# A change to a kernel

A Trainium2 kernel in raw Bass. Each change is traced through the code before it is run; then its result is given, and at the end why.

## The inputs

From the reference program:

~~~python
kernel_name = 'mk_macaron_d4_jaxref_r8_a52e1c'
~~~

The reference program's inputs, by name, type and shape:

~~~text
L0_attn_x: float32 [8, 256, 128]
L0_attn_w_qkv: float32 [128, 384]
L0_attn_w_out: float32 [128, 128]
L0_ffn_wqkv: float32 [2, 128, 1536]
L0_ffn_q_scale: float32 [2, 64]
L0_ffn_k_scale: float32 [2, 64]
L0_ffn_wo: float32 [2, 512, 128]
L0_ffn_ln_g: float32 [2, 128]
L0_ffn_ln_b: float32 [2, 128]
L0_ffn_w1: float32 [2, 128, 682]
L0_ffn_b1: float32 [2, 682]
L0_ffn_w2: float32 [2, 341, 128]
L0_ffn_b2: float32 [2, 128]
L1_attn_w_qkv: float32 [128, 384]
L1_attn_b_qkv: float32 [384]
L1_attn_w_out: float32 [128, 128]
L1_attn_b_out: float32 [128]
L1_ffn_W_fc: float32 [512, 128]
L1_ffn_W_proj: float32 [128, 512]
L2_attn_random_phases: float32 [128]
L2_attn_W_mag: float32 [128, 128]
L2_attn_b_mag: float32 [128]
L2_attn_W_q: float32 [128, 128]
L2_attn_b_q: float32 [128]
L2_attn_ln_g: float32 [512]
L2_attn_ln_b: float32 [512]
L2_attn_W1: float32 [256, 512]
L2_attn_b1: float32 [256]
L2_attn_W2: float32 [128, 256]
L2_attn_b2: float32 [128]
L2_ffn_W: float32 [128, 128]
L2_ffn_b: float32 [128]
L2_ffn_V_r: float32 [128, 32]
L2_ffn_C: float32 [128, 32]
L3_attn_gamma: float32 [128]
L3_attn_w_qkva: float32 [384, 128]
L3_ffn_ln1_g: float32 [128]
L3_ffn_ln1_b: float32 [128]
L3_ffn_ln2_g: float32 [128]
L3_ffn_ln2_b: float32 [128]
L3_ffn_mha_wq: float32 [2, 128, 16, 8]
L3_ffn_mha_bq: float32 [2, 16, 8]
L3_ffn_mha_wk: float32 [2, 128, 16, 8]
L3_ffn_mha_bk: float32 [2, 16, 8]
L3_ffn_mha_wv: float32 [2, 128, 16, 8]
L3_ffn_mha_bv: float32 [2, 16, 8]
L3_ffn_mha_wo: float32 [2, 16, 8, 128]
L3_ffn_mha_bo: float32 [2, 128]
L3_ffn_mha_rw: float32 [128, 2]
L3_ffn_mha_rb: float32 [2]
L3_ffn_ffn_rw: float32 [128, 8]
L3_ffn_ffn_rb: float32 [8]
L3_ffn_fw1: float32 [8, 128, 256]
L3_ffn_fw2: float32 [8, 256, 128]
~~~

## The kernel

This version passes the check below. Parts that the changes do not touch are left out, as marked.

~~~python
from contextlib import ExitStack
import numpy as np
import concourse.bass as bass
from concourse import mybir
F32 = mybir.dt.float32
BF16 = mybir.dt.bfloat16
U32 = mybir.dt.uint32
ALU = mybir.AluOpType
ACT = mybir.ActivationFunctionType
AXX = mybir.AxisListType.X
P = 128
BATCH, SEQ = 8, 256
TOKENS = BATCH * SEQ
CHUNK = 512
NCHUNK = TOKENS // CHUNK
PER = CHUNK // SEQ
BANK = 512
BANKS = 8
MASKED = -3.0e38
# ... lines 20 to 24 left out
HEADS, KD = 16, P // 16
# ... lines 26 to 28 left out
    at, out = 0, {}
# ... lines 30 to 47 left out
PARTS, STACKS = 3, 4
SLOTS = ((0, 2), (1, 1), (2, 0), (0, 1), (1, 0), (0, 0))
# ... lines 50 to 64 left out
        self.sem, self.base = sem, base
# ... lines 66 to 69 left out
        self.eng, self.sem, self.n = eng, sem, 0
    def did(self, inst):
        inst.then_inc(self.sem, 1)
        self.n += 1
    def wait_ge(self):
        self.eng.wait_ge(self.sem, self.n)
class Arena:
    def __init__(self, whole, columns):
        self.whole, self.columns, self.used = whole, columns, 0
    def take(self, columns, rows=P):
        at = self.used
# ... lines 81 to 83 left out
    def take_bf16(self, columns, rows=P):
        return self.take((columns + 1) // 2, rows).bitcast(BF16)
def seqs(ap, n=PER):
    return ap.rearrange("p (b s) -> p b s", b=n)
def table(ap, n=PER):
    return ap.unsqueeze(1).to_broadcast([ap.shape[0], n, SEQ])
def chunk(c):
    return slice(c * CHUNK, (c + 1) * CHUNK)
# ... lines 92 to 107 left out
        self.ps = ctx.enter_context(nc.psum_tensor("ps", [P, BANKS, BANK], F32))
# ... lines 109 to 115 left out
        self.mask_q, self.mask_k = self.masks_b[:, 0:3 * P], self.masks_b[:, 3 * P:6 * P]
# ... lines 117 to 119 left out
    def sbuf(self, name, shape, dtype=F32):
# ... lines 121 to 133 left out
        at, n = CONST[name]
# ... lines 135 to 138 left out
        at, n = W[group][name]
        return self.wt[group][:, at:at + n]
    def mm(self, o, lhsT, rhs, start=True, stop=True):
        return self.nc.tensor.matmul(o, lhsT, rhs, start=start, stop=stop, skip_group_check=True)
# ... lines 143 to 145 left out
        self.arena = k.arena()
    def sig(self, name, per):
        return self.k.flag(name, per)
    def wait_ge(self, eng, flag, n):
        if n > 0:
            eng.wait_ge(flag.sem, flag.at(n))
# ... lines 152 to 155 left out
    def vector(self, eng, ch):
        pass
# ... lines 158 to 161 left out
class Norm(Stage):
    def __init__(self, k, src, dst, eps, sq, sd, scale=None, shift=None):
        super().__init__(k, "norm")
        self.src, self.dst, self.eps, self.sq, self.sd, self.scale, self.shift = src, dst, eps, sq, sd, scale, shift
# ... lines 166 to 168 left out
    def sig(self, name, per):
        return self.k.flag(f"norm_{name}", per)
    def wait_done(self, eng, c):
        self.wait_ge(eng, self.done, c + 1)
    def tensor(self, eng, src_ready=None):
        k, ps = self.k, self.k.ps
        for c in range(NCHUNK + 1):
            if c < NCHUNK:
                if src_ready is not None:
                    src_ready(eng, c)
                k.mm(ps[:, 2 * c, :], k.K("center"), self.src[:, chunk(c)]).then_inc(self.centered.sem, 1)
            if c > 0:
                self.wait_ge(eng, self.squared, c)
                k.mm(ps[:, 2 * c - 1, :], k.K("mean"), self.sq[:, chunk(c - 1)]).then_inc(self.summed.sem, 1)
    def scalar(self, eng):
        k, ps, S = self.k, self.k.ps, self.k.nc.scalar
        S.preload_act_table_set("natural_log_exp_and_others")
        for c in range(NCHUNK + 1):
# ... lines 187 to 189 left out
            if c > 0:
                sd = self.sd[:, chunk(c - 1)]
                self.wait_ge(eng, self.summed, c)
# ... lines 193 to 199 stand in the diff
            d = self.dst[:, chunk(c)]
            if self.scale is None:
                h = V.tensor_tensor(d, ps[:, 2 * c, :], self.sd[:, chunk(c)], ALU.mult)
            else:
                ch.did(V.scalar_tensor_tensor(d, ps[:, 2 * c, :], k.C(self.scale), self.sd[:, chunk(c)], ALU.mult, ALU.mult))
# ... lines 205 to 210 stand in the diff
    dv, sv = seqs(dst[64:P, cs]), seqs(src[64:P, cs])
    V.memset(dv[:, :, 0:1], 0.0)
    return V.tensor_copy(dv[:, :, 1:SEQ], sv[:, :, 0:SEQ - 1])
# ... lines 214 to 216 left out
        self.norm = Norm(k, k.X, k.X0, "eps5", self.arena.take(TOKENS), self.arena.take(TOKENS))
# ... lines 218 to 221 left out
    def vector(self, eng, ch):
        self.norm.vector(eng, ch)
class L0Attend(Stage):
    GROUPS, BLOCKS, TILES = 2 * BATCH, 8, 4
    def __init__(self, k, l):
# ... lines 227 to 229 left out
        self.H = [a.take(CHUNK) for _ in range(2)]
        self.tabs = [a.take(2 * SEQ).rearrange("p (t s) -> p t s", t=2) for _ in range(4)]
        self.y = [a.take(self.BLOCKS * CHUNK).rearrange("p (i s) -> p i s", i=self.BLOCKS) for _ in range(2)]
        self.prod = [a.take(2 * CHUNK).rearrange("p (t s) -> p t s", t=2) for _ in range(3)]
        self.sq = [a.take(CHUNK) for _ in range(self.BLOCKS)]
# ... lines 235 to 241 left out
        self.mx, self.negm, self.total, self.rinv = ([a.take(8) for _ in range(2)] for _ in range(4))
# ... lines 243 to 250 left out
        self.scored, self.topped, self.weighed, self.o_copied = (self.sig(n, G) for n in ("scored", "topped", "weighed", "o_copied"))
        self.exped, self.inverted, self.scaled, self.turned, self.turn_copied = (
            self.sig(n, 2 * G) for n in ("exped", "inverted", "scaled", "turned", "turn_copied"))
# ... lines 254 to 266 left out
    def bank(self, G, at):
# ... lines 268 to 275 left out
    def project(self, eng, G, second):
# ... lines 277 to 284 left out
        k.mm(k.ps[:, self.bank(G, 1 + second), :], k.wp(self.w, "qkv")[:, i * P:(i + 1) * P], self.H[c % 2]).then_inc(self.projected.sem, 1)
    def value(self, eng, G):
        k, v = self.k, self.value_at(G)
        c, at = v // self.TILES, v % self.TILES * P
        self.read(eng, 2 * (G + 4) + 1)
        self.wait_ge(eng, self.v_copied, v - 1)
        k.mm(k.ps[:, self.bank(G, 0), :], self.H[c % 2][:, at:at + P], k.wp(self.w, "qkv")[:, 2 * INNER:3 * INNER]).then_inc(self.valued.sem, 1)
# ... lines 292 to 299 left out
    def score(self, eng, G):
        k, ps, mm = self.k, self.k.ps, self.k.mm
        b, g, at = G // 2, G % 2, G // 2 % PER * SEQ
# ... lines 303 to 305 left out
        self.wait_ge(eng, self.exped, 2 * G)
        for j in range(4):
            mm(ps[:, j, 0:SEQ], k.ident_b[:], k.local, stop=False)
        for half in range(2):
            for j in range(4):
                rows = slice(32 * j, 32 * j + 32)
                mm(ps[:, j, 0:P], y[rows, 2 * g + half, at:at + P], y[rows, 4 + 2 * g + half, at:at + P], start=False, stop=half == 1)
        for half in range(2):
            for w in range(2):
                q0 = at + P + w * WINDOW
                for j in range(4):
                    rows = slice(32 * j, 32 * j + 32)
# ... lines 318 to 320 left out
    def keys(self, y, w):
# ... lines 322 to 335 left out
    def weigh(self, eng, G):
        k, mm = self.k, self.k.mm
# ... lines 338 to 341 left out
        for p in range(2):
            pt = self.probT[(2 * G + p) % 4]
# ... lines 344 to 355 left out
        k, ps = self.k, self.k.ps
# ... lines 357 to 397 left out
    def exps(self, eng, G, p):
        k, S = self.k, self.k.nc.scalar
        b, g = G // 2, G % 2
        rn = self.rn[b // PER % 2]
        if p == 0:
            self.wait_ge(eng, self.topped, G + 1)
        self.wait_ge(eng, self.turned, 2 * (G - 2) + p + 1)
        for j in (2 * p, 2 * p + 1):
            for t in range(2):
                at = 2 * j + t
                o = S.activation(self.prob[G % 2][:, j, t, :], k.ps[:, j, t * P:(t + 1) * P], ACT.Exp, bias=self.negm[G % 2][:, at:at + 1],
                                 scale=rn[:, 2 * (b % PER) + t, 4 * g + j:4 * g + j + 1], accum_out=self.total[G % 2][:, at:at + 1])
        o.then_inc(self.exped.sem, 1)
    def square(self, eng, G, second):
# ... lines 412 to 417 left out
        self.k.nc.scalar.activation(self.sq[i], self.k.ps[:, self.bank(G, 1 + second), :], ACT.Square).then_inc(self.squared.sem, 1)
    def shift_low(self, eng, c):
        self.wait_ge(eng, self.valued, self.TILES * (c - 1))
        shift_scalar(self.k.nc.scalar, self.k.X0[:, chunk(c)], self.H[c % 2], slice(0, CHUNK)).then_inc(self.low_shifted.sem, 1)
    def scalar(self, eng, ch):
        k, ps, S = self.k, self.k.ps, self.k.nc.scalar
        S.preload_act_table_set("natural_log_exp_and_others")
        self.shift_low(eng, 0)
        for G in self.steps():
# ... lines 427 to 432 left out
            if c is not None:
# ... lines 434 to 437 left out
                S.activation(rn, rn, ACT.Exp, scale=-0.5).then_inc(self.rooted.sem, 1)
# ... lines 439 to 459 left out
    def value_copy(self, eng, G):
# ... lines 461 to 464 left out
        self.k.nc.vector.tensor_copy(self.va[b % 3][:, 2 * (v % 2), :], self.k.ps[:, self.bank(G, 0), :]).then_inc(self.v_copied.sem, 1)
# ... lines 466 to 469 left out
    def invert(self, eng, ch, q):
        G, at = q // 2, q % 2 * 4
        self.wait_ge(eng, self.exped, q + 1)
# ... lines 473 to 476 left out
        V = self.k.nc.vector
        V.memset(dv[:, :, 0:1], 0.0)
        V.tensor_copy(dv[:, :, 1:SEQ], sv[:, :, 0:SEQ - 1]).then_inc(self.high_shifted.sem, 1)
    def vector(self, eng, ch):
        k, ps, V, l = self.k, self.k.ps, self.k.nc.vector, self.l
# ... lines 482 to 490 left out
        for G in self.steps():
            c = self.normed_at(G)
            if self.live(G):
# ... lines 494 to 498 left out
                V.scalar_tensor_tensor(self.negm[G % 2].rearrange("p (j t) -> p j t", t=2), self.mx[G % 2].rearrange("p (j t) -> p j t", t=2), -1.0, rq,
                                       ALU.mult, ALU.mult).then_inc(self.topped.sem, 1)
# ... lines 501 to 505 left out
            if c is not None:
                rows = ps[:, 7, :].rearrange("p (x m d) -> p x m d", x=4, m=4)[:, :, :, 0:4]
                self.wait_ge(eng, self.columned, c + 1)
                V.tensor_scalar(self.norms2.rearrange("p x (m d) -> p x m d", m=4), rows, 1e-24, None, ALU.max).then_inc(self.clamped.sem, 1)
# ... lines 510 to 533 left out
        V, rn, s, t = self.k.nc.vector, self.rn[c % 2], self.norms2, self.trial
# ... lines 535 to 555 left out
    def scale(self, eng, q):
# ... lines 557 to 593 left out
        self.norm = Norm(k, self.H2, self.N2, "eps5", a.take(TOKENS), a.take(TOKENS), f"L0_lg{l}", f"L0_lb{l}")
# ... lines 595 to 600 left out
        k, ps, mm = self.k, self.k.ps, self.k.mm
# ... lines 602 to 624 left out
        k, ps, S = self.k, self.k.ps, self.k.nc.scalar
# ... lines 626 to 635 left out
    def vector(self, eng, ch):
        k, ps, V = self.k, self.k.ps, self.k.nc.vector
        for c in range(NCHUNK):
            shift_vector(V, k.X0, self.H2, chunk(c)).then_inc(self.high_shifted.sem, 1)
        self.norm.vector(eng, ch)
        for u in range(3 * NCHUNK + 2):
            c, j = u // 3, u % 3
            if c < NCHUNK:
                at, n = HID_BLOCKS[j]
                self.wait_ge(eng, self.down, c - 1)
                self.wait_ge(eng, self.gelued, u + 1)
                V.scalar_tensor_tensor(self.hh[c % 2][0:n, j * CHUNK:(j + 1) * CHUNK], ps[0:n, 2 * (u % 2), :],
                                       k.C(f"L0_b1{self.l}_{j}")[0:n, :], self.g[u % 2][0:n, :], ALU.add, ALU.mult).then_inc(self.gated.sem, 1)
            c = (u - 4) // 3
            if c >= 0 and j == 1:
                cs = chunk(c)
                self.wait_ge(eng, self.down, c + 1)
                x = V.scalar_tensor_tensor(k.X0[:, cs], ps[:, 4 + c % 2, :], k.C(f"L0_b2{self.l}"), k.X0[:, cs], ALU.add, ALU.add)
                x.then_inc(self.added.sem, 1)
                if self.last:
                    self.wait_ge(eng, self.added, c + 1)
                    V.scalar_tensor_tensor(k.X[:, cs], k.X0[:, cs], 0.5, k.X[:, cs], ALU.mult, ALU.add)
class L0Scan(Stage):
# ... lines 659 to 662 left out
        self.norm = Norm(k, k.X, self.h, "eps5", a.take(TOKENS), a.take(TOKENS))
# ... lines 664 to 666 left out
        self.keys, self.values, self.queries = (self.sig(n, NCHUNK) for n in ("keys", "values", "queries"))
# ... lines 668 to 670 left out
    def tensor(self, eng, ch):
        k, ps, mm = self.k, self.k.ps, self.k.mm
# ... lines 673 to 681 left out
        for n in range(NCHUNK + 1):
# ... lines 683 to 688 left out
            if n < NCHUNK:
# ... lines 690 to 692 left out
                self.project(1, n).then_inc(self.keys.sem, 1)
# ... lines 694 to 704 left out
    def scalar(self, eng, ch):
        k, ps, S = self.k, self.k.ps, self.k.nc.scalar
# ... lines 707 to 710 left out
        for c in range(NCHUNK):
            self.wait_ge(eng, self.keys, c + 1)
            S.activation(self.k1[:, chunk(c)], ps[:, 0, :], ACT.Copy).then_inc(self.copied.sem, 1)
            S.activation(self.t2[:, chunk(c)], ps[:, 1, :], ACT.Copy).then_inc(self.copied.sem, 1)
    def vector(self, eng, ch):
        k, ps, V = self.k, self.k.ps, self.k.nc.vector
        self.norm.vector(eng, ch)
        ch.did(V.memset(self.keep, 1.0))
        ch.wait_ge()
        ch.did(V.memset(seqs(self.keep, BATCH)[:, :, 0:1], 0.0))
        for n in range(NCHUNK + 1):
            c = n - 1
            if c >= 0:
                k1, t2, cum = self.k1[:, chunk(c)], self.t2[:, chunk(c)], self.cum[:, chunk(c)]
                self.wait_ge(eng, self.added, c + 1)
                ch.wait_ge()
                ch.did(V.tensor_tensor_scan(cum, self.keep[:, chunk(c)], self.kv[:, chunk(c)], 0.0, ALU.mult, ALU.add))
                ch.wait_ge()
                self.wait_ge(eng, self.queries, c + 1)
                V.tensor_tensor(k1, cum, ps[:, 4, :], ALU.mult).then_inc(self.weighed.sem, 1)
                V.tensor_tensor(t2, cum, ps[:, 5, :], ALU.mult).then_inc(self.weighed.sem, 1)
            if n < NCHUNK:
                k1, t2 = self.k1[:, chunk(n)], self.t2[:, chunk(n)]
                self.wait_ge(eng, self.copied, 2 * n + 2)
                self.wait_ge(eng, self.values, n + 1)
                V.tensor_tensor(k1, k1, ps[:, 2, :], ALU.mult).then_inc(self.keyed.sem, 1)
                V.tensor_tensor(t2, t2, ps[:, 3, :], ALU.mult).then_inc(self.keyed.sem, 1)
            if c >= 0:
                X = k.X[:, chunk(c)]
                self.wait_ge(eng, self.out, c + 1)
                V.tensor_tensor(X, X, ps[:, 6 + c % 2, :], ALU.add).then_inc(self.done.sem, 1)
# ... lines 742 to 746 left out
class Spike(Stage):
# ... lines 748 to 751 left out
        self.norm = Norm(k, k.X, self.h, "eps5", a.take(TOKENS), a.take(TOKENS))
# ... lines 753 to 756 left out
    def tensor(self, eng, ch):
        k, ps, mm = self.k, self.k.ps, self.k.mm
# ... lines 759 to 761 left out
        for c in range(NCHUNK):
# ... lines 763 to 769 left out
            for j in range(4):
                self.wait_ge(eng, self.squared, 4 * c + j + 1)
                m = mm(ps[:, ob, :], k.wp("L1f", "projT")[:, j * P:(j + 1) * P], self.relu[c % 2][:, j * CHUNK:(j + 1) * CHUNK], start=j == 0, stop=j == 3)
            m.then_inc(self.down.sem, 1)
    def scalar(self, eng, ch):
        k, ps, S = self.k, self.k.ps, self.k.nc.scalar
        self.norm.scalar(eng)
        for c in range(NCHUNK):
            self.wait_ge(eng, self.down, c - 1)
            for j in range(4):
                r = self.relu[c % 2][:, j * CHUNK:(j + 1) * CHUNK]
# ... lines 781 to 786 left out
    def vector(self, eng, ch):
        k, V = self.k, self.k.nc.vector
        self.norm.vector(eng, ch)
        for c in range(NCHUNK):
            cs = chunk(c)
            y, mem, u, acc = self.y[:, cs], self.mem[:, cs], self.u[:, cs], self.acc[:, cs]
            self.wait_ge(eng, self.copied, c + 1)
            ch.did(V.tensor_scalar(mem, y, -1.0, None, ALU.mult))
            ch.wait_ge()
            V.tensor_scalar(acc, mem, -1.0, None, ALU.is_lt)
            for _ in range(SPIKE_STEPS - 1):
                ch.did(V.scalar_tensor_tensor(u, mem, BETA, y, ALU.mult, ALU.subtract))
                ch.wait_ge()
                ch.did(V.scalar_tensor_tensor(mem, mem, -1.0, u, ALU.is_lt, ALU.add))
                ch.wait_ge()
                ch.did(V.scalar_tensor_tensor(acc, mem, -1.0, acc, ALU.is_lt, ALU.add))
            ch.wait_ge()
            V.scalar_tensor_tensor(k.X[:, cs], acc, 0.5 / SPIKE_STEPS, k.X[:, cs], ALU.mult, ALU.add)
class SmallHeads(Stage):
    PAIRS, QUADS, LAG = HEADS // 2, HEADS // 4, 25
    STACKS, ROWS = STACKS, KD * len(SLOTS)
    def __init__(self, k, name, group, tag, members, causal):
        super().__init__(k, name)
        a = self.arena
        self.group, self.tag, self.members, self.units, self.causal = group, tag, members, BATCH * members, causal
        self.h = a.take(TOKENS)
        self.whole = [a.take(TOKENS) for _ in range(self.STACKS)]
        self.buffer2 = self.whole[2:4]
        self.stacks = [t.bitcast(BF16).rearrange("p (x g s) -> p x g s", x=2, g=self.PAIRS) for t in self.whole]
        self.q, self.kk = [t[:, 0] for t in self.stacks], [t[:, 1] for t in self.stacks]
# ... lines 817 to 823 stand in the diff
        self.mx_parts = [a.take_bf16(2 * PARTS * HEADS).rearrange("p (x a g) -> p x a g", x=4, a=PARTS) for _ in range(2)]
        self.mx_rows = [a.take_bf16(SEQ, PARTS * HEADS) for _ in range(2)]
        self.pt = [a.take(2 * BANK).rearrange("p (h c) -> p h c", h=2) for _ in range(4)]
        self.raw = a.take(BANK)
        self.rinv = a.take(2 * HEADS).rearrange("p (a j) -> p a j", j=2)
        self.ctx = a.take(2 * P)
        self.ctxT = [a.take(SEQ) for _ in range(2)]
        self.scale = float(1.0 / np.sqrt(np.float32(KD)))
        self.n1 = P if causal else SEQ
        U, H = self.units, HEADS
        self.cleared, self.opened = self.sig("cleared", 1), self.sig("opened", 1)
        self.projected, self.biased, self.low = (self.sig(n, U) for n in ("projected", "biased", "low"))
# ... lines 836 to 842 stand in the diff
        self.summed, self.added = self.sig("summed", BATCH), self.sig("added", BATCH)
        self.loads = 2 * len(RUNS)
        turns = [(U + self.STACKS - 1 - i) // self.STACKS for i in range(self.STACKS)]
# ... lines 846 to 848 left out
    def steps(self):
        for s in range(-2 * HEADS, HEADS * (self.units + 2) + 12):
            yield s, s // HEADS, s % HEADS
    def pair_at(self, s):
        g = (s - self.LAG) // 2
        return g if s % 2 and 0 <= g < self.PAIRS * self.units else None
    def quad_at(self, s):
# ... lines 856 to 861 stand in the diff
        return self.is_unit(u) and u % self.members == self.members - 1
    def wait_out(self, eng, u):
        self.wait_ge(eng, self.added, (u + 1) // self.members)
    def heads_tensor(self, eng):
        k_, ps, mm, T, U = self.k, self.k.ps, self.k.mm, self.k.nc.tensor, self.units
        for s, k, i in self.steps():
            if s == 1 - 2 * HEADS:
# ... lines 869 to 882 left out
            if i == 3 and self.is_unit(u):
                self.wait_ge(eng, self.mx_split, u + 1)
                self.wait_ge(eng, self.biased, min(k + 3, U))
                self.wait_ge(eng, self.ctx_copied, k - 3)
                self.wait_out(eng, k - 4)
                for t in range(2):
                    o = mm(ps[0:PARTS * HEADS, 7, t * P:(t + 1) * P], self.mx_parts[u % 2][:, 2 * t:2 * t + 2].rearrange("p e a g -> p (e a g)"), k_.ident_b[:])
                o.then_inc(self.mx_turned.sem, 1)
            u = k - 3
            if i == 5 and self.is_unit(u):
                self.wait_ge(eng, self.raw_copied, u + 1)
                self.wait_ge(eng, self.mx_copied, min(k, U))
                self.wait_ge(eng, self.v_copied, min(k, U))
# ... lines 896 to 900 left out
            if i == 7 and self.is_unit(k):
                self.wait_ge(eng, self.biased, min(k + 3, U))
# ... lines 903 to 908 left out
            if i == 9 and self.is_unit(u):
                self.wait_ge(eng, self.scaled, u + 1)
                self.wait_ge(eng, self.v_copied, min(k + 1, U))
# ... lines 912 to 917 left out
            if self.is_unit(k):
                e, q, kk = i % 2, self.q[k % self.STACKS], self.kk[k % self.STACKS]
                rows = slice(64 * e, 64 * e + self.ROWS)
# ... lines 921 to 948 stand in the diff
                    self.wait_ge(eng, self.v_copied, u + 1)
                    self.wait_ge(eng, self.raw_copied, u)
                c, j = x // 2, x % 2
                for t, (st, cnt, at) in enumerate(((0, SEQ, 0), (SEQ - self.n1, self.n1, SEQ))):
                    for f in range(4):
                        h = 4 * x + f
                        v = self.va[u % 3][:, t * HEADS + h, (KD + 1) * (1 - j):(KD + 1) * (3 - j)]
                        o = mm(ps[32 * f:32 * f + 2 * (KD + 1), 6, c * SEQ + st:c * SEQ + st + cnt], v,
                               self.pt[(2 * w + f // 2) % 4][:, f % 2, at:at + cnt], start=j == 0 and t == 0, stop=j == 1 and t == 1)
                o.then_inc(self.weighed.sem, 1)
    def heads_scalar(self, eng):
        k_, ps, S = self.k, self.k.ps, self.k.nc.scalar
        for s, k, i in self.steps():
            if s == 1 - 2 * HEADS:
# ... lines 963 to 971 left out
            if i == 3 and self.is_unit(u):
                self.wait_ge(eng, self.mx_turned, u + 1)
                if u >= 2:
                    stacked = self.mx_stacked[(u - 2) % self.STACKS]
                    eng.wait_ge(stacked.sem, stacked.at(32 * ((u - 2) // self.STACKS + 1)))
                S.activation(self.mx_rows[u % 2], ps[0:PARTS * HEADS, 7, 0:SEQ], ACT.Copy).then_inc(self.mx_copied.sem, 1)
# ... lines 978 to 984 left out
            u = k - 3
            if i == 9 and self.is_unit(u):
                self.wait_ge(eng, self.turned_again, u + 1)
# ... lines 988 to 997 stand in the diff
                self.wait_ge(eng, self.weighed, w + 1)
                self.wait_ge(eng, self.turned, u)
                S.activation(self.raw, ps[:, 6, :], ACT.Copy).then_inc(self.raw_copied.sem, 1)
    def heads_vector(self, eng, ch):
        ps, V = self.k.ps, self.k.nc.vector
        for s, k, i in self.steps():
            if self.is_unit(k):
                self.wait_ge(eng, self.scored, s + 1)
                if i == 0:
                    self.wait_ge(eng, self.mx_split, k - 1)
                at = self.PAIRS * (i % 2) + i // 2
# ... lines 1009 to 1017 stand in the diff
                self.wait_ge(eng, self.turned, u + 1)
                rows = ps[:, 7, :].rearrange("p (a d) -> p a d", d=32)[:, :, 0:2 * (KD + 1)].rearrange("p a (j d) -> p a j d", j=2)
                ch.did(V.reciprocal(self.rinv, rows[:, :, :, KD]))
                ch.wait_ge()
                self.wait_ge(eng, self.turned_again, u)
                V.tensor_tensor(self.ctx.rearrange("p (a j d) -> p a j d", j=2, d=KD), rows[:, :, :, 0:KD],
                                self.rinv.unsqueeze(3).to_broadcast([P, HEADS, 2, KD]), ALU.mult).then_inc(self.scaled.sem, 1)
# ... lines 1025 to 1027 left out
    def heads_gpsimd(self, eng, ch):
        G, U = self.k.nc.gpsimd, self.units
        for s, k, i in self.steps():
# ... lines 1031 to 1037 stand in the diff
                mx, parts = self.mx[u % 2], self.mx_parts[u % 2]
                self.wait_ge(eng, self.topped, HEADS * (u + 1))
                self.wait_ge(eng, self.mx_turned, u - 1)
                mx = mx.rearrange("p t (e g) -> p (t e) g", e=2)
                ch.did(G.tensor_copy(parts[:, :, 0, :], mx))
                ch.wait_ge()
                ch.did(G.tensor_tensor(self.mx_rest, mx, parts[:, :, 0, :], ALU.subtract))
# ... lines 1045 to 1049 left out
            if i == 0 and self.is_unit(u):
                qk = self.qk[u % 2]
                self.wait_ge(eng, self.biased, u + 1)
                if u:
                    out = self.parts_out[(u - 1) % self.STACKS]
                    eng.wait_ge(out.sem, out.at(16 * ((u - 1) // self.STACKS + 1)))
# ... lines 1056 to 1065 left out
    def sync(self, eng):
        U = self.units
        for k in range(-2, U + 1):
            u = k - 1
            if self.is_unit(u):
                st, stacked = self.q[u % self.STACKS], self.mx_stacked[u % self.STACKS]
                self.wait_ge(eng, self.mx_copied, u + 1)
                for e in range(2):
                    row, at = 64 * e + self.ROWS, e * PARTS * self.PAIRS
                    eng.dma_start(st[row:row + PARTS], self.mx_rows[u % 2][at:at + PARTS * self.PAIRS, :]).then_inc(stacked.sem, 16)
            u = k + 2
            if self.is_unit(u):
                i, turn = u % self.STACKS, u // self.STACKS
# ... lines 1079 to 1083 left out
                eng.wait_ge(out.sem, out.at(16 * (turn + 1)))
                if u == 2:
                    self.last_norm.wait_done(eng, 3)
# ... lines 1087 to 1093 stand in the diff
                    for e in range(2):
                        row = 64 * e + KD * slot
                        pair = rows[e, 0:2 * apart].rearrange("(x r) c -> r x c", x=2)
# ... lines 1097 to 1117 left out
class L1Attend(SmallHeads):
    def __init__(self, k):
        super().__init__(k, "l1_attend", "L1a", "L1", 1, True)
        self.norm = self.last_norm = Norm(k, k.X, self.h, "eps5", *self.buffer2)
# ... lines 1122 to 1130 left out
    def vector(self, eng, ch):
        self.norm.vector(eng, ch)
        self.norm.wait_done(eng, 3)
        self.open_bank(eng)
        self.heads_vector(eng, ch)
# ... lines 1136 to 1145 left out
    def out_vector(self, b):
        X = self.k.X[:, b * SEQ:(b + 1) * SEQ]
        self.k.nc.vector.scalar_tensor_tensor(X, self.k.ps[:, 7, 0:SEQ], self.k.C("L1_bo"), X, ALU.add, ALU.add).then_inc(self.added.sem, 1)
class L2Ffn(Stage):
# ... lines 1150 to 1154 left out
        self.norm = Norm(k, k.X, self.h, "eps5", a.take(TOKENS), a.take(TOKENS))
# ... lines 1156 to 1158 left out
        k, ps, mm = self.k, self.k.ps, self.k.mm
# ... lines 1160 to 1169 left out
    def scalar(self, eng, ch):
        k, ps, S = self.k, self.k.ps, self.k.nc.scalar
# ... lines 1172 to 1176 left out
        for c in range(NCHUNK):
            self.wait_ge(eng, self.up, c + 1)
            S.activation(self.y[:, chunk(c)], ps[:, 2 * c, :], ACT.Identity, bias=self.half_b, scale=0.5).then_inc(self.copied.sem, 1)
    def vector(self, eng, ch):
        k, V = self.k, self.k.nc.vector
        self.norm.vector(eng, ch)
        for c in range(NCHUNK):
            self.wait_ge(eng, self.copied, c + 1)
            V.tensor_tensor(k.X[:, chunk(c)], k.X[:, chunk(c)], self.y[:, chunk(c)], ALU.add)
# ... lines 1186 to 1191 left out
class L2Attend(Stage):
# ... lines 1193 to 1198 left out
        self.norm = Norm(k, k.X, self.h, "eps5", *work)
# ... lines 1200 to 1203 left out
        self.wx, self.tr, self.ti, self.mr, self.mi, self.am, self.kk, self.ang, self.dev = (a.take(n) for _ in range(9))
# ... lines 1205 to 1219 left out
        k, ps, mm = self.k, self.k.ps, self.k.mm
# ... lines 1221 to 1265 left out
    def sines(self, eng, n, r, sin_out, cos_out):
        S = self.k.nc.scalar
# ... lines 1268 to 1271 left out
        S.activation(cos_out, cos_out, ACT.Sin, bias=self.quarter, scale=-1.0).then_inc(self.sined.sem, 1)
    def scalar(self, eng, ch):
        k, ps, S = self.k, self.k.ps, self.k.nc.scalar
# ... lines 1275 to 1281 left out
        for n in range(NCHUNK + 1):
            c = n - 1
            old = self.ctxb[c % 2]
            if n < NCHUNK:
                self.wait_ge(eng, self.accumulated, n + 1)
                S.activation(self.am, self.am, ACT.Ln, bias=k.C("eps8"), scale=5.0).then_inc(self.am_logged.sem, 1)
                self.wait_ge(eng, self.am_logged, n + 1)
                S.activation(self.am, self.am, ACT.Exp, scale=-0.5).then_inc(self.am_ready.sem, 1)
            if c >= 0:
# ... lines 1291 to 1296 left out
                S.activation(self.dev, ps[:, 1, :], ACT.Ln, bias=k.C("eps5"), scale=0.25).then_inc(self.dev_logged.sem, 1)
                self.wait_ge(eng, self.dev_logged, c + 1)
                S.activation(self.dev, self.dev, ACT.Exp, scale=-0.5).then_inc(self.dev_ready.sem, 1)
# ... lines 1300 to 1310 left out
        V = self.k.nc.vector
# ... lines 1312 to 1322 left out
    def phases(self, eng, ch, n):
        k, V = self.k, self.k.nc.vector
# ... lines 1325 to 1329 left out
        self.reduce(ch, self.ang, self.kk, self.ang).then_inc(self.reduced.sem, 1)
    def weights(self, eng, n):
        V, mag = self.k.nc.vector, self.mag[:, chunk(n)]
# ... lines 1333 to 1338 left out
        V, x = self.k.nc.vector, self.k.X[:, chunk(c)]
        self.wait_ge(eng, self.down, c + 1)
        V.scalar_tensor_tensor(x, self.k.ps[:, 4 + 2 * (c % 2), :], self.k.C("L2_b2"), x, ALU.add, ALU.add).then_inc(self.added.sem, 1)
    def vector(self, eng, ch):
        k, ps, V = self.k, self.k.ps, self.k.nc.vector
        TT = V.tensor_tensor
# ... lines 1345 to 1365 left out
        for n in range(NCHUNK + 1):
# ... lines 1367 to 1374 left out
            if n < NCHUNK:
# ... lines 1376 to 1384 left out
                TT(self.mi, self.mi, self.am, ALU.mult).then_inc(self.scaled.sem, 1)
# ... lines 1386 to 1394 left out
                TT(ctx[:, 3, :], ctx[:, 3, :], self.cross[1], ALU.subtract).then_inc(self.retrieved.sem, 1)
# ... lines 1396 to 1406 left out
    def gpsimd(self, eng, ch):
        G = self.k.nc.gpsimd
        self.wait_ge(eng, self.sined, 1)
        for n in range(NCHUNK):
# ... lines 1411 to 1414 left out
            G.tensor_tensor(seqs(self.ti), seqs(self.wx), table(self.sphi), ALU.mult).then_inc(self.parted.sem, 1)
# ... lines 1416 to 1418 left out
            G.tensor_tensor(seqs(ctx[:, 1, :]), seqs(hc), table(self.sphi), ALU.mult).then_inc(self.carried.sem, 1)
# ... lines 1420 to 1424 left out
class L3Scan(Stage):
# ... lines 1426 to 1430 left out
        self.norm = Norm(k, k.X, self.h, "eps5", self.sq, self.sd)
# ... lines 1432 to 1436 left out
    def tensor(self, eng, ch):
        k, ps, mm = self.k, self.k.ps, self.k.mm
        self.norm.tensor(eng)
        for c in range(NCHUNK):
            self.wait_ge(eng, self.squared, c + 1)
            mm(ps[:, 2 * c + 1, :], k.K("mean"), self.sq[:, chunk(c)]).then_inc(self.summed.sem, 1)
# ... lines 1443 to 1449 left out
    def scalar(self, eng, ch):
        k, ps, S = self.k, self.k.ps, self.k.nc.scalar
# ... lines 1452 to 1455 left out
        for c in range(NCHUNK):
# ... lines 1457 to 1460 left out
            S.activation(sd, sd, ACT.Exp, scale=-0.5).then_inc(self.rooted.sem, 1)
# ... lines 1462 to 1464 left out
    def vector(self, eng, ch):
        k, ps, V = self.k, self.k.ps, self.k.nc.vector
        if self.r == 0:
            eng.wait_ge(k.loaded["L3a"], 16)
        ch.did(V.tensor_scalar(self.wg, k.wp("L3a", "qkvaT"), k.C("gamma"), float(np.float32(np.sqrt(P))), ALU.mult, ALU.mult))
        ch.wait_ge()
        self.norm.vector(eng, ch)
        for c in range(NCHUNK):
            self.wait_ge(eng, self.summed, c + 1)
            V.tensor_scalar(self.sd[:, chunk(c)], ps[:, 2 * c + 1, :], float(P), 1e-24, ALU.mult, ALU.max).then_inc(self.clamped.sem, 1)
        for c in range(NCHUNK):
            h = self.h[:, chunk(c)]
            self.wait_ge(eng, self.rooted, c + 1)
            V.tensor_tensor(h, h, self.sd[:, chunk(c)], ALU.mult).then_inc(self.scaled.sem, 1)
        for c in range(NCHUNK):
            cs, banks = chunk(c), self.BANKS[c % 2]
            self.wait_ge(eng, self.projected, c + 1)
            self.wait_ge(eng, self.opened, c + 1)
            ch.did(V.tensor_tensor_scan(self.cum[:, cs], self.gate[:, cs], ps[:, banks[1], :], 0.0, ALU.mult, ALU.add))
            ch.wait_ge()
            V.tensor_tensor(self.q[:, cs], self.cum[:, cs], ps[:, banks[0], :], ALU.mult).then_inc(self.held.sem, 1)
            self.wait_ge(eng, self.held, c + 1)
            V.tensor_tensor(k.X[:, cs], k.X[:, cs], self.q[:, cs], ALU.add)
    def gpsimd(self, eng, ch):
        for c in range(NCHUNK):
            self.wait_ge(eng, self.gated, c + 1)
            self.k.nc.gpsimd.memset(seqs(self.gate[:, chunk(c)])[:, :, 0:1], 0.0).then_inc(self.opened.sem, 1)
class Router:
    def __init__(self, stage, n, lo, e, probs, rep, mean, small):
        self.s, self.n, self.lo, self.e, self.probs, self.rep, self.mean, self.small = stage, n, lo, e, probs, rep, mean, small
        self.meaned, self.summed, self.shifted, self.exped = (stage.sig(x, 1) for x in ("route_meaned", "route_summed", "route_shifted", "route_exped"))
    def tensor(self, eng):
# ... lines 1497 to 1500 left out
        for i in range(self.e):
            m = k.mm(k.ps[:, 7, i * BATCH:(i + 1) * BATCH], self.rep[:, i, :], self.mean)
        m.then_inc(self.summed.sem, 1)
# ... lines 1504 to 1515 stand in the diff
        s.wait_ge(eng, self.summed, 1)
        ch.did(V.tensor_tensor(v, k.ps[:, 7, 0:e * BATCH].rearrange("p (e b) -> p b e", e=e),
                               k.wp("L3m", "rb")[:, self.lo:self.lo + e].unsqueeze(1).to_broadcast([P, BATCH, e]), ALU.add))
        ch.wait_ge()
        ch.did(V.tensor_reduce(mx, v, AXX, ALU.max))
        ch.wait_ge()
        V.tensor_tensor(v, v, mx.unsqueeze(2).to_broadcast([P, BATCH, e]), ALU.subtract).then_inc(self.shifted.sem, 1)
        s.wait_ge(eng, self.exped, 1)
        ch.did(V.tensor_reduce(mx, v, AXX, ALU.add))
        ch.wait_ge()
        ch.did(V.reciprocal(mx, mx))
        ch.wait_ge()
        ch.did(V.tensor_tensor(v, v, mx.unsqueeze(2).to_broadcast([P, BATCH, e]), ALU.mult))
        ch.wait_ge()
class L3Attend(SmallHeads):
    def __init__(self, k):
# ... lines 1532 to 1535 left out
        self.norm = self.last_norm = Norm(k, k.X0, self.h, "eps6", *work, "ln1_g", "ln1_b")
        rep = self.buffer2[0][:, 0:EXPERTS * P].rearrange("p (e c) -> p e c", e=EXPERTS)
        mean, small, self.bop = (a.take(BATCH) for _ in range(3))
        self.bvp = a.take(M * BATCH)
        self.mp = k.probs[:, 0:M * BATCH]
        self.router = Router(self, self.h, 0, M, self.mp, rep, mean, small)
# ... lines 1542 to 1551 left out
    def route_tensor(self, eng):
        self.wait_ge(eng, self.biased, 1)
        self.router.tensor(eng)
# ... lines 1555 to 1557 left out
        self.heads_scalar(eng)
    def route_scalar(self, eng):
        self.router.scalar(eng)
# ... lines 1561 to 1567 stand in the diff
        ch.did(V.tensor_scalar(self.bop, mpv[:, :, 0:1].rearrange("p b e -> p (b e)"), k.C("bo0"), None, ALU.mult))
        ch.wait_ge()
        V.scalar_tensor_tensor(self.bop, mpv[:, :, 1:2].rearrange("p b e -> p (b e)"), k.C("bo1"), self.bop, ALU.mult, ALU.add)
        for m in range(M_EXPERTS):
            o = V.tensor_scalar(self.bvp.rearrange("p (b e) -> p b e", e=M_EXPERTS)[:, :, m:m + 1], mpv[:, :, m:m + 1], k.C(f"vL3_{m}"), None, ALU.mult)
        o.then_inc(self.prepared.sem, 1)
        self.open_bank(eng)
        self.heads_vector(eng, ch)
# ... lines 1576 to 1578 left out
    def values_scalar(self, u):
        return self.k.nc.scalar.activation(self.va[u % 3][:, :, KD + 1:2 * KD + 1], self.k.ps[:, 7, 0:2 * P].rearrange("p (n d) -> p n d", d=KD),
                                           ACT.Copy, scale=self.mp[:, u:u + 1])
# ... lines 1582 to 1592 left out
class L3Experts(Stage):
    def __init__(self, k):
# ... lines 1595 to 1598 left out
        self.norm = Norm(k, k.X0, self.n2, "eps6", *work, "ln2_g", "ln2_b")
        rep = work[0][:, 0:EXPERTS * P].rearrange("p (e c) -> p e c", e=EXPERTS)
        mean, self.small = (a.take(BATCH) for _ in range(2))
        self.ep = k.probs[:, 0:EXPERTS * BATCH]
        self.router = Router(self, self.n2, M_EXPERTS, EXPERTS, self.ep, rep, mean, self.small)
        self.gt, self.eq = (a.take(BATCH * EXPERTS * EXPERTS).rearrange("p (b e f) -> p b e f", b=BATCH, e=EXPERTS) for _ in range(2))
# ... lines 1605 to 1614 left out
    def tensor(self, eng, ch):
        k, ps, mm = self.k, self.k.ps, self.k.mm
        self.norm.tensor(eng)
        self.norm.wait_done(eng, 3)
        self.router.tensor(eng)
# ... lines 1620 to 1637 left out
    def scalar(self, eng, ch):
        k, ps, S = self.k, self.k.ps, self.k.nc.scalar
        self.norm.scalar(eng)
        self.router.scalar(eng)
        for n in range(TOP_K * BATCH):
            self.wait_ge(eng, self.up, n + 1)
            self.wait_ge(eng, self.down, n - 2)
            S.activation(self.hb[n % 3], ps[:, n % 4, :], ACT.Gelu).then_inc(self.gelued.sem, 1)
    def vector(self, eng, ch):
# ... lines 1647 to 1668 stand in the diff
        ch.did(V.tensor_reduce(self.small, pv, AXX, ALU.add))
        ch.wait_ge()
        ch.did(V.reciprocal(self.small, self.small))
        ch.wait_ge()
        ch.did(TT(pv, pv, self.small.unsqueeze(2).to_broadcast([P, BATCH, E]), ALU.mult))
        ch.wait_ge()
        pick = self.pick.rearrange("p (b e) -> p b e", e=E)
        for x in range(TOP_K):
            for what, result in ((k.K("expert_row").unsqueeze(1).to_broadcast([P, BATCH, E]), self.rowf), (pv, self.gates)):
                ch.did(V.scalar_tensor_tensor(pick, rv, float(x), what, ALU.is_equal, ALU.mult))
                ch.wait_ge()
                ch.did(V.tensor_reduce(result[:, x * BATCH:(x + 1) * BATCH], pick, AXX, ALU.add))
# ... lines 1681 to 1684 left out
        for n in range(N + 2):
# ... lines 1686 to 1690 left out
            if u >= 0 and u % TOP_K == TOP_K - 1:
# ... lines 1692 to 1694 left out
                TT(k.X0[:, bs], k.X0[:, bs], ps[:, 4 + b % 2, 0:SEQ], ALU.add).then_inc(self.added.sem, 1)
                self.wait_ge(eng, self.added, b + 1)
                V.scalar_tensor_tensor(k.X[:, bs], k.X0[:, bs], 0.5, k.X[:, bs], ALU.mult, ALU.add)
    def gpsimd(self, eng, ch):
        G = self.k.nc.gpsimd
        self.wait_ge(eng, self.rows_ready, 1)
        for n in range(TOP_K * BATCH):
            b, x = n // TOP_K, n % TOP_K
            rows = self.row_no[:, x * BATCH + b:x * BATCH + b + 1]
            eng.indirect_dma_start(self.chosen[n], None, self.k.ins["experts"], bass.IndirectOffsetOnAxis(ap=rows, axis=0)).then_inc(self.arrived[n].sem, 16)
# ... lines 1705 to 1713 left out
def program(nc, ins, out, stages=tuple(range(12))):
    with ExitStack() as ctx:
# ... lines 1716 to 1720 left out
        with nc.Block() as block:
            @block.sync
            def _(eng):
# ... lines 1724 to 1732 left out
                for i in range(STACKS):
                    eng.dma_start(k.scratch[i, 2 * PARTS, 0:PARTS * HEADS], k.minus[:]).then_inc(k.minus_stored, 16)
# ... lines 1735 to 1783 left out
def constants():
# ... lines 1785 to 1789 left out
    causal = np.where(j > i, MASKED, 0.0)
# ... lines 1791 to 1921 left out
~~~

## The check

Each version is built for the chip and then run in the instruction-level simulator with its race detector on. The run must end, and the outputs must be finite and agree with the reference within bounds. A version can fail by a data race, a semaphore race, a deadlock, NaN or inf, wrong values, a read of memory that it has not written, or a refusal by the build. The simulator fills memory that was never written with NaN and refuses most reads of bytes that still belong to an earlier tile.

## Change 1, to the kernel above

~~~diff
--- before.py
+++ after.py
@@ -193,7 +193,7 @@
                 S.activation(sd, ps[:, 2 * c - 1, :], ACT.Ln, bias=k.C(self.eps)).then_inc(self.logged.sem, 1)
                 self.wait_ge(eng, self.logged, c)
                 S.activation(sd, sd, ACT.Exp, scale=-0.5).then_inc(self.inverted.sem, 1)
-    def vector(self, eng, ch):
+    def vector(self, eng, ch, each=None):
         k, ps, V = self.k, self.k.ps, self.k.nc.vector
         for c in range(NCHUNK):
             self.wait_ge(eng, self.inverted, c + 1)
@@ -205,6 +205,10 @@
                 ch.wait_ge()
                 h = V.tensor_scalar(d, d, k.C(self.shift), None, ALU.add)
             h.then_inc(self.done.sem, 1)
+            if each is not None and c:
+                each(eng, ch, c - 1)
+        if each is not None:
+            each(eng, ch, NCHUNK - 1)
 def shift_scalar(S, src, dst, cs):
     return S.activation(dst[0:64, cs], src[0:64, cs], ACT.Copy)
 def shift_vector(V, src, dst, cs):
@@ -817,7 +821,7 @@
         self.qk = [a.take(2 * SEQ).rearrange("p (x s) -> p x s", x=2) for _ in range(2)]
         self.rest = a.take(2 * SEQ).rearrange("p (x s) -> p x s", x=2)
         self.parts = a.take_bf16(2 * PARTS * SEQ).rearrange("p (a s) -> p a s", a=2 * PARTS)
-        self.masked = a.take_bf16(2 * 3 * P).rearrange("p (e s) -> p e s", e=2)
+        self.masked = a.take_bf16(3 * 3 * P).rearrange("p (e s) -> p e s", e=3)
         self.va = [a.take(2 * HEADS * 3 * (KD + 1)).rearrange("p (n d) -> p n d", n=2 * HEADS) for _ in range(3)]
         self.mx = [a.take(2 * HEADS).rearrange("p (t h) -> p t h", t=2) for _ in range(2)]
         self.mx_rest = a.take(2 * HEADS).rearrange("p (x g) -> p x g", x=4)
@@ -836,7 +840,7 @@
         self.valued, self.v_copied = self.sig("valued", U), self.sig("v_copied", U)
         self.scored, self.topped = self.sig("scored", H * U), self.sig("topped", H * U)
         self.mx_split, self.mx_turned, self.mx_copied = (self.sig(n, U) for n in ("mx_split", "mx_turned", "mx_copied"))
-        self.shifted, self.exped, self.selected = (self.sig(n, self.PAIRS * U) for n in ("shifted", "exped", "selected"))
+        self.shifted, self.exped, self.selected = self.sig("shifted", H * U), self.sig("exped", H * U), self.sig("selected", self.PAIRS * U)
         self.weighed = self.sig("weighed", self.QUADS * U)
         self.raw_copied, self.turned, self.scaled, self.turned_again, self.ctx_copied = (
             self.sig(n, U) for n in ("raw_copied", "turned", "scaled", "turned_again", "ctx_copied"))
@@ -856,6 +860,10 @@
         s -= self.LAG + (7 if self.causal else 5)
         w = s // 4
         return w if s % 4 == 0 and 0 <= w < self.QUADS * self.units else None
+    def score_bank(self, s):
+        return (0, 1, 5)[s % 3]
+    def shifted_bank(self, h):
+        return 2 + h % 3
     def is_unit(self, u):
         return 0 <= u < self.units
     def ends_batch(self, u):
@@ -921,28 +929,29 @@
                 if i == 0:
                     stacked = self.stacked[k % self.STACKS]
                     eng.wait_ge(stacked.sem, stacked.at(16 * self.loads * (k // self.STACKS + 1)))
-                self.wait_ge(eng, self.topped, s - 1)
+                self.wait_ge(eng, self.topped, s - 2)
                 for t in range(2):
                     keys = SEQ if t else self.n1
-                    o = mm(ps[:, e, t * self.n1:t * self.n1 + keys], q[rows, i // 2, t * P:(t + 1) * P], kk[rows, i // 2, 0:keys])
+                    o = mm(ps[:, self.score_bank(s), t * self.n1:t * self.n1 + keys], q[rows, i // 2, t * P:(t + 1) * P], kk[rows, i // 2, 0:keys])
                 o.then_inc(self.scored.sem, 1)
             g = self.pair_at(s)
             if g is not None:
                 u, x = g // self.PAIRS, g % self.PAIRS
-                q, kk, bank = self.q[u % self.STACKS], self.kk[u % self.STACKS], 2 + 2 * (g % 2)
+                q, kk = self.q[u % self.STACKS], self.kk[u % self.STACKS]
                 if x == 0:
                     stacked = self.mx_stacked[u % self.STACKS]
                     eng.wait_ge(stacked.sem, stacked.at(32 * (u // self.STACKS + 1)))
-                self.wait_ge(eng, self.exped, g - 1)
+                self.wait_ge(eng, self.exped, 2 * g - 1)
                 for t, (st, cnt, at) in enumerate(((0, SEQ, 0), (SEQ - self.n1, self.n1, SEQ))):
                     for e in range(2):
                         rows = slice(64 * e, 64 * e + self.ROWS + PARTS)
-                        o = mm(ps[:, bank + e, at:at + cnt], kk[rows, x, t * P:(t + 1) * P], q[rows, x, st:st + cnt])
-                o.then_inc(self.shifted.sem, 1)
+                        o = mm(ps[:, self.shifted_bank(2 * g + e), at:at + cnt], kk[rows, x, t * P:(t + 1) * P], q[rows, x, st:st + cnt])
+                        if t:
+                            o.then_inc(self.shifted.sem, 1)
             w = self.quad_at(s)
             if w is not None:
                 u, x = w // self.QUADS, w % self.QUADS
-                self.wait_ge(eng, self.selected if self.causal else self.exped, 2 * w + 2)
+                self.wait_ge(eng, *((self.selected, 2 * w + 2) if self.causal else (self.exped, 4 * w + 4)))
                 if w == 0:
                     self.wait_ge(eng, self.opened, 1)
                 if x == 0:
@@ -988,10 +997,11 @@
                 self.context_scalar(eng, u)
             g = self.pair_at(s)
             if g is not None:
-                bank, both = 2 + 2 * (g % 2), SEQ + self.n1
-                self.wait_ge(eng, self.shifted, g + 1)
+                both = SEQ + self.n1
                 self.wait_ge(eng, self.weighed, (g - 4) // 2 + 1)
-                S.activation(self.pt[g % 4][:, :, 0:both], ps[:, bank:bank + 2, 0:both], ACT.Exp, scale=self.scale).then_inc(self.exped.sem, 1)
+                for e in range(2):
+                    self.wait_ge(eng, self.shifted, 2 * g + e + 1)
+                    S.activation(self.pt[g % 4][:, e, 0:both], ps[:, self.shifted_bank(2 * g + e), 0:both], ACT.Exp, scale=self.scale).then_inc(self.exped.sem, 1)
             w = self.quad_at(s)
             if w is not None and w % self.QUADS == self.QUADS - 1:
                 u = w // self.QUADS
@@ -1009,9 +1019,9 @@
                 mx = self.mx[k % 2][:, :, at:at + 1]
                 if self.causal:
                     for t, (st, end) in enumerate(((0, P), (P, 3 * P))):
-                        o = V.tensor_tensor_reduce(self.masked[:, i % 2, st:end], ps[:, i % 2, st:end], self.k.mask_q[:, st:end], 1.0, MASKED, ALU.add, ALU.max, mx[:, t])
+                        o = V.tensor_tensor_reduce(self.masked[:, s % 3, st:end], ps[:, self.score_bank(s), st:end], self.k.mask_q[:, st:end], 1.0, MASKED, ALU.add, ALU.max, mx[:, t])
                 else:
-                    o = V.tensor_reduce(mx, ps[:, i % 2, :].rearrange("p (t s) -> p t s", t=2), AXX, ALU.max)
+                    o = V.tensor_reduce(mx, ps[:, self.score_bank(s), :].rearrange("p (t s) -> p t s", t=2), AXX, ALU.max)
                 o.then_inc(self.topped.sem, 1)
             u = k - 3
             if i == 5 and self.is_unit(u):
@@ -1031,7 +1041,7 @@
             g = self.pair_at(s)
             if self.causal and g is not None:
                 pt = self.pt[g % 4][:, :, 0:3 * P].rearrange("p h (b c) -> p h b c", b=3)[:, :, 0:3:2]
-                self.wait_ge(eng, self.exped, g + 1)
+                self.wait_ge(eng, self.exped, 2 * g + 2)
                 G.affine_select(pt, pt, [[0, 2], [0, 2], [1, P]], ALU.is_ge, 0.0, base=0, channel_multiplier=-1).then_inc(self.selected.sem, 1)
             u = k - 1
             if i == 0 and self.is_unit(u):
@@ -1087,7 +1097,7 @@
                     self.wait_prepared(eng)
                 if u == 0 and self.r == 0:
                     eng.wait_ge(self.k.minus_stored, 16 * self.STACKS)
-                self.wait_ge(eng, self.shifted, self.PAIRS * (u - 3))
+                self.wait_ge(eng, self.shifted, HEADS * (u - 3))
                 rows = scratch.rearrange("a (r e g) s -> e (a r) (g s)", g=self.PAIRS, e=2)
                 to = self.stacks[i].rearrange("p x g s -> p x (g s)")
                 for slot, n, apart in RUNS:
@@ -1504,12 +1514,15 @@
     def scalar(self, eng):
         self.s.wait_ge(eng, self.shifted, 1)
         self.s.k.nc.scalar.activation(self.probs, self.probs, ACT.Exp).then_inc(self.exped.sem, 1)
+    def sum_tokens(self, eng, ch, c):
+        n = CHUNK // SEQ
+        self.s.norm.wait_done(eng, c)
+        ch.did(self.s.k.nc.vector.tensor_reduce(self.mean[:, c * n:(c + 1) * n], seqs(self.n[:, chunk(c)], n), AXX, ALU.add))
     def vector(self, eng, ch):
         s, k, V, e, mx = self.s, self.s.k, self.s.k.nc.vector, self.e, self.small
         v = self.probs.rearrange("p (b e) -> p b e", e=e)
         if s.r == 0:
             eng.wait_ge(k.loaded["L3m"], 16)
-        ch.did(V.tensor_reduce(self.mean, seqs(self.n, BATCH), AXX, ALU.add))
         ch.wait_ge()
         V.tensor_scalar(self.mean, self.mean, 1.0 / SEQ, None, ALU.mult)
         V.tensor_copy(self.rep[:, 0:e, :], k.wp("L3m", "rw")[:, self.lo:self.lo + e].unsqueeze(2).to_broadcast([P, e, P])).then_inc(self.meaned.sem, 1)
@@ -1561,7 +1574,7 @@
     def vector(self, eng, ch):
         k, V = self.k, self.k.nc.vector
         self.first.vector(eng, ch)
-        self.norm.vector(eng, ch)
+        self.norm.vector(eng, ch, self.router.sum_tokens)
         self.norm.wait_done(eng, 3)
         self.router.vector(eng, ch)
         mpv = self.mp.rearrange("p (b e) -> p b e", e=M_EXPERTS)
@@ -1647,22 +1660,20 @@
         k, ps, V = self.k, self.k.ps, self.k.nc.vector
         E, N = EXPERTS, TOP_K * BATCH
         TT = V.tensor_tensor
-        self.norm.vector(eng, ch)
+        self.norm.vector(eng, ch, self.router.sum_tokens)
         self.norm.wait_done(eng, 3)
         self.router.vector(eng, ch)
         pv, rv = self.ep.rearrange("p (b e) -> p b e", e=E), self.rank.rearrange("p (b e) -> p b e", e=E)
         earlier = k.K("earlier").rearrange("p (e f) -> p e f", e=E)
-        for b in range(BATCH):
-            mine, other = pv[:, b, :].unsqueeze(2).to_broadcast([P, E, E]), pv[:, b, :].unsqueeze(1).to_broadcast([P, E, E])
-            gt, eq = self.gt[:, b], self.eq[:, b]
-            TT(gt, other, mine, ALU.is_gt)
-            ch.did(TT(eq, other, mine, ALU.is_equal))
-            ch.wait_ge()
-            ch.did(TT(eq, eq, earlier, ALU.mult))
-            ch.wait_ge()
-            ch.did(TT(gt, gt, eq, ALU.add))
-            ch.wait_ge()
-            ch.did(V.tensor_reduce(rv[:, b, :], gt, AXX, ALU.add))
+        mine, other = pv.unsqueeze(3).to_broadcast([P, BATCH, E, E]), pv.unsqueeze(2).to_broadcast([P, BATCH, E, E])
+        TT(self.gt, other, mine, ALU.is_gt)
+        ch.did(TT(self.eq, other, mine, ALU.is_equal))
+        ch.wait_ge()
+        ch.did(TT(self.eq, self.eq, earlier.unsqueeze(1).to_broadcast([P, BATCH, E, E]), ALU.mult))
+        ch.wait_ge()
+        ch.did(TT(self.gt, self.gt, self.eq, ALU.add))
+        ch.wait_ge()
+        ch.did(V.tensor_reduce(rv, self.gt, AXX, ALU.add))
         ch.wait_ge()
         ch.did(V.scalar_tensor_tensor(self.ep, self.rank, float(TOP_K), self.ep, ALU.is_lt, ALU.mult))
         ch.wait_ge()
~~~

### Trace

**Step 1, the diff in order.**
- `Norm.vector` gains `each=None`, called with c-1 after chunk c and once more for the last chunk.
- `masked` grows from 2 to 3 slots of 384 bf16, which adds 192 fp32 columns (768 bytes).
- `shifted` and `exped` now count heads (H*U); `selected` still counts pairs.
- New `score_bank(s)` = (0,1,5)[s%3] and `shifted_bank(h)` = 2 + h%3.
- Tensor: the score wait is `topped, s - 2`, the pair wait is `exped, 2 * g - 1`, there is an increment per head, and the non-causal quad wait is `exped, 4 * w + 4`.
- Scalar: one Exp per head. Vector: the reductions read `score_bank(s)`. GpSimd: `exped, 2 * g + 2`. Sync: `shifted, HEADS * (u - 3)`.
- Router: the token sum moves to `sum_tokens`, passed as `each` in L3Attend and L3Experts.
- L3Experts: the rank loop over b becomes batched operations over [P, BATCH, E, E].

**Step 2, `each` and the `done` counts.** Could a sum read a chunk of the normed tensor too early? At c=0 nothing is called. At c=1, after the done increment for chunk 1, `sum_tokens(…,0)` waits `done` for 1; at c=3 it waits 3; the closing call with c=3 waits 4. `wait_done(eng, c)` is `c + 1`, so each call waits for exactly the chunk it reads. The vector queue has already issued that increment, so it cannot block itself. The Trainium skill's Vector engine page warns that the DRAIN does not make a same-engine read-after-write safe; here the semaphore wait supplies the order.

**Step 3, shape and consumer of the sums.** n = 512 // 256 = 2. Output `mean[:, 2c:2c+2]` is [P,2] and input `seqs(self.n[:, chunk(c)], 2)` is [P,2,256], reduced over the last axis. Four calls fill columns 0..7, which is all of BATCH. Each sum is wrapped in `ch.did`, and the retained `ch.wait_ge()` in `Router.vector` precedes `V.tensor_scalar(self.mean, …)`, so all four have completed. The removed full reduction had no other wait. `mean` is its own `a.take(BATCH)`, separate from `rep`, which lies over `buffer2[0]` or `work[0]`; writing it during the norm therefore touches no norm scratch. The source names agree too: `Router(self, self.h…)` with `Norm(k, k.X0, self.h…)`, and `self.n2` in both places in L3Experts. How stages are separated is left out, so nothing is concluded about earlier stages' bytes.

**Step 4, score banks.** Does a relaxed topped wait let a score overwrite an unread one? For s=0,1,2 the banks are 0,1,5 and the wait is skipped. At s=3 (bank 0) topped ≥ 1 means score 0 is reduced. At s=17 (bank 5) topped ≥ 15 covers score 14, the previous user of bank 5. In general the previous user is s-3 and s-2 increments cover 0..s-3. The reader uses `score_bank(s)` after `scored, s + 1`, with the same s. The carry across units works because s is global and HEADS=16 need not divide by 3.

**Step 5, `masked[:, s % 3]`.** The scratch rotates with period 3. The write at s follows `scored` s+1, which follows topped ≥ s-2, so the write at s-3 has finished. Two slots would no longer be ordered by that chain; three are. The 768 bytes are small, and the arena total cannot be formed from the printed lines.

**Step 6, bank 5 at the stage's start.** Norm puts its mean for chunk 2 into bank 2c-1 = 5 with c=3, read by the scalar Ln. Score s=2 now writes bank 5 with no topped wait. Is Ln ordered before it? The score waits `stacked` for unit 0 (the i==0 wait on the same queue), whose data starts from GpSimd's `biased, u + 1`. The line that increments `biased` is left out. Bank 1 holds the chunk-1 mean and was already taken at s=1 under that same chain, but that mean is an earlier one, so it does not prove bank 5. No printed line contradicts the order, and none fully shows it; this stays the open residue. Printed uses of banks 6 and 7 are weighing and the shared bank; none of the visible head lines puts anything else into bank 5.

**Step 7, shifted banks.** Heads 2g and 2g+1 use banks 2 + h%3. g=0: banks 2,3, no wait. g=1: heads 2,3, banks 4,2; the wait is exped ≥ 1, so head 0, bank 2's last user, is read. g=2: heads 4,5, banks 3,4; exped ≥ 3 covers heads 1 and 2. Generally heads 2g-3 and 2g-2 must be finished, and 2g-1 counts 0..2g-2. Scores use 0,1,5 and shifted uses 2,3,4, so the sets are disjoint, as bank-level ordering requires.

**Step 8, increments per head.** The matmul order is t0e0, t0e1, t1e0 (+1), t1e1 (+1). The tensor-engine page says matmuls complete in program order, so count 2g+1 means both parts of head 2g are written. Scalar waits `2 * g + e + 1` for head e and reads only that bank, while the tensor engine may still write the other. Both t parts use disjoint columns with start, so a cleared bit loses no sum.

**Step 9, converted waits.** Quad w uses pairs 2w and 2w+1, heads 4w..4w+3: exped 4w+4 is right; causal keeps selected 2w+2. GpSimd needs both heads of g: 2g+2. Sync reuses the stack of unit u-4: HEADS*(u-3) covers heads through that unit. The flag totals of H*U match two increments per pair. All printed waits on both flags are converted.

**Step 10, can the tighter pair wait deadlock?** Pair g is issued at s = 25+2g and now needs the first Exp of pair g-1, issued by scalar at s = 23+2g. That Exp needs weighed through quad (g-5)//2. For odd g, the causal quad step is 32+4w = 22+2g, already issued; non-causal is two earlier. Example g=7: pair step 39, Exp of pair 6 needs quad 1 at step 36 (its wait is (6-4)//2+1 = 2), before 39. Scalar's printed waits up to step 23+2g name tensor results of that step or earlier (`mx_turned`, `turned_again`, `weighed`). No cycle appears.

**Step 11, batched rank.** `mine` is [P,B,E,1] broadcast, `other` is [P,B,1,E] broadcast; with index (b,e,f) this gives other=pv[b,f] and mine=pv[b,e], as per b before. Are the patterns legal? The Trainium skill's DVE page gives tensor_tensor three 3-D patterns; each operand here has three free dims. The unchanged `ctx` multiply, whose `rows` has steps 32, 9 and 1, has that rank as well, which indicates that the partition is not counted. The `earlier` broadcast over b has step 0. The reduction takes [P,B,E,E] to [P,B,E]. Waits sit after eq, after eq*earlier, after gt+eq and after the reduction. The first gt lacks its own increment, but two later waited instructions on the in-order queue separate it from its reader.

**Step 12, weighing.** No printed line yields a fault. The riskiest new access is the tensor write of head 2g+1 into the bank of head 2g-2, closed by `self.wait_ge(eng, self.exped, 2 * g - 1)`; the early use of bank 5 is the remaining doubt, resting on unseen lines, and would be a data race. The forecast is a pass.

Verdict before the run: it passes the check (chance of passing: 86 in 100).

### Result

The version passed the check. It also gave the right result on a Trainium2 chip.

## Why change 1 passed

A near version failed with a data race:

~~~text
RaceCondition: Single-core race (core 0)
WRITE(arena) without proper synchronization with prior op WRITE(arena) which is DVE instruction #1046, but this WRITE is only synchronized with DVE instructions through #1044.
[cut]
~~~

From that version to this one:

~~~diff
--- before.py
+++ after.py
@@ -822,5 +822,5 @@
         self.rest = a.take(2 * SEQ).rearrange("p (x s) -> p x s", x=2)
         self.parts = a.take_bf16(2 * PARTS * SEQ).rearrange("p (a s) -> p a s", a=2 * PARTS)
-        self.masked = a.take_bf16(2 * 3 * P).rearrange("p (e s) -> p e s", e=2)
+        self.masked = a.take_bf16(3 * 3 * P).rearrange("p (e s) -> p e s", e=3)
         self.va = [a.take(2 * HEADS * 3 * (KD + 1)).rearrange("p (n d) -> p n d", n=2 * HEADS) for _ in range(3)]
         self.mx = [a.take(2 * HEADS).rearrange("p (t h) -> p t h", t=2) for _ in range(2)]
@@ -1020,5 +1020,5 @@
                 if self.causal:
                     for t, (st, end) in enumerate(((0, P), (P, 3 * P))):
-                        o = V.tensor_tensor_reduce(self.masked[:, i % 2, st:end], ps[:, self.score_bank(s), st:end], self.k.mask_q[:, st:end], 1.0, MASKED, ALU.add, ALU.max, mx[:, t])
+                        o = V.tensor_tensor_reduce(self.masked[:, s % 3, st:end], ps[:, self.score_bank(s), st:end], self.k.mask_q[:, st:end], 1.0, MASKED, ALU.add, ALU.max, mx[:, t])
                 else:
                     o = V.tensor_reduce(mx, ps[:, self.score_bank(s), :].rearrange("p (t s) -> p t s", t=2), AXX, ALU.max)
~~~

The weak place is `masked`, a scratch that every causal `tensor_tensor_reduce` writes. No printed line reads it, but the checker orders writes too.

The change relaxes the score's wait from `topped, s - 1` to `topped, s - 2`. The vector write at s waits `scored, s + 1`. That score followed topped ≥ s-2, so the reductions of scores 0 to s-3 are complete. At s=2 nothing printed orders the reduction of s-2.

With `s % 3` the previous writer of a slot is s-3, exactly the last one covered. With `i % 2` it is s-2, one beyond the cover, first at s=2 by the printed waits. The near version differs only in the slot count and this index. Its message reports a write over a write in `arena`, synchronized through #1044 but not #1046, both DVE; the pair is likely the reductions of s-2 and s.

In the kernel before the change two slots were enough, because `topped, s - 1` covered s-2.

The deciding rule comes from the message and the diff: a later DVE write to the same bytes needs a completed wait, or an explicit drain, that covers the earlier one. The score banks need the same distance of three, and `(0, 1, 5)[s % 3]` gives it.

The trace in hindsight. Step 5 decided it: it derives the s-3 cover and says that "Two slots would no longer be ordered by that chain", which is the near version's failure. Steps 4 and 7 recount correctly for the banks.

Step 6 is false in "Bank 1 holds the chunk-1 mean": `ps[:, 2 * c - 1, :]` with `chunk(c - 1)` puts chunk 0's mean in bank 1, and chunk 1's in bank 3. Its doubt about bank 5 rested on left-out lines; the checker run settles it for the simulator.

Step 10 rested partly on left-out waits, and its statement that the scalar's printed waits name tensor results passes over the wait on `stacked.sem`, which counts DMAs. Step 11 inferred the legal rank from the `ctx` multiply; the run reported no deadlock and no refusal.

To carry over. When a cross-engine wait is relaxed by one step to deepen a PSUM rotation, recount every buffer that the same wait protected, including write-only scratch: its slot count must match the new distance, unless another wait or an explicit drain orders the rewrite.
